# A change to a kernel

A Trainium2 kernel in raw Bass. Each change is traced through the code before it is run; then its result is given, and at the end why.

## The inputs

From the reference program:

~~~python
kernel_name = 'mk_macaron_d1_jaxref_r4_37a46c'
_drawn_inputs = setup_inputs
def setup_inputs(seed: int=0):
    np.random.seed(seed)
    _w = jnp.asarray
    def _L0_attn_setup():
        import jax, jax.numpy as jnp
        import numpy as np
        H = 16
        def _split_heads(t):
            B, N, D = t.shape
            return t.reshape(B, N, H, D // H).transpose(0, 2, 1, 3)
        key = jax.random.key(seed)
        ks = jax.random.split(key, 9)
        B, N, D = (4, 1024, 256)
        mk = lambda k, shape: jax.random.normal(k, shape, dtype=jnp.float32) * 0.02
        return {'x': jax.random.normal(ks[0], (B, N, D), dtype=jnp.float32), 'Wq': mk(ks[1], (D, D)), 'bq': mk(ks[2], (D,)), 'Wk': mk(ks[3], (D, D)), 'bk': mk(ks[4], (D,)), 'Wv': mk(ks[5], (D, D)), 'bv': mk(ks[6], (D,)), 'Wo': mk(ks[7], (D, D)), 'bo': mk(ks[8], (D,))}
    _L0_attn_in = _L0_attn_setup()
    def _L0_ffn_setup():
        import jax, jax.numpy as jnp
        import numpy as np
        E = 8
        K = 2
        CF = 1.25
        key = jax.random.key(seed)
        kx, kr, kg, ku, kd = jax.random.split(key, 5)
        D, F = (256, 1024)
        x = jax.random.normal(kx, (4, 512, D), dtype=jnp.float32)
        router_w = 0.02 * jax.random.normal(kr, (E, D), dtype=jnp.float32)
        wg = jax.random.normal(kg, (E, D, F), dtype=jnp.float32) / np.sqrt(D)
        wu = jax.random.normal(ku, (E, D, F), dtype=jnp.float32) / np.sqrt(D)
        wd = jax.random.normal(kd, (E, F, D), dtype=jnp.float32) / np.sqrt(F)
        return {'x': x, 'router_w': router_w, 'wg': wg, 'wu': wu, 'wd': wd}
    _L0_ffn_in = _L0_ffn_setup()
    _d = {'L0_attn_x': _L0_attn_in['x'], 'L0_attn_Wq': _L0_attn_in['Wq'], 'L0_attn_bq': _L0_attn_in['bq'], 'L0_attn_Wk': _L0_attn_in['Wk'], 'L0_attn_bk': _L0_attn_in['bk'], 'L0_attn_Wv': _L0_attn_in['Wv'], 'L0_attn_bv': _L0_attn_in['bv'], 'L0_attn_Wo': _L0_attn_in['Wo'], 'L0_attn_bo': _L0_attn_in['bo'], 'L0_ffn_router_w': _L0_ffn_in['router_w'], 'L0_ffn_wg': _L0_ffn_in['wg'], 'L0_ffn_wu': _L0_ffn_in['wu'], 'L0_ffn_wd': _L0_ffn_in['wd']}
    _x0 = _d['L0_attn_x']
    _d['L0_attn_x'] = jax.random.normal(jax.random.fold_in(jax.random.key(seed), 1), (4, 2048, 256), dtype=_x0.dtype)
    del _x0
    return _d
def setup_inputs(seed=0):
    import zlib
    import numpy as np
    out = dict(_drawn_inputs(seed))
    spreads = {}
    factors = {'L0_attn_Wq': 26.057,
     'L0_attn_bq': 200.0,
     'L0_attn_Wv': 8.0,
     'L0_attn_bv': 5.917,
     'L0_attn_Wo': 6.276}
    for name, (base, spread) in spreads.items():
        noise = np.random.default_rng([zlib.crc32(name.encode()), seed]).standard_normal(out[name].shape)
        drawn = base * np.exp(spread * noise) if base else spread * noise
        out[name] = jnp.asarray(drawn.astype(out[name].dtype))
    for name, factor in factors.items():
        out[name] = (out[name] * factor).astype(out[name].dtype)
    return out
~~~

## The kernel

This version passes the check below. Parts that the changes do not touch are left out, as marked.

~~~python
import concourse.bass as bass
from concourse import mybir
from contextlib import ExitStack
from collections import namedtuple
def macaron_block(nc, x, wq, bq, wv, bv, wo, bo, router_w, wg, wu, wd, out):
    f32, f16, b16, i32, u32, i16 = (mybir.dt.float32, mybir.dt.float16, mybir.dt.bfloat16,
                               mybir.dt.int32, mybir.dt.uint32, mybir.dt.int16)
    ALU, ACT, AX = mybir.AluOpType, mybir.ActivationFunctionType, mybir.AxisListType
    add, sub, mult = ALU.add, ALU.subtract, ALU.mult
    P = 128
    B, SEQ, D = x.shape
    N = B * SEQ
    E, _, F = wg.shape
    C = int(1.25 * N / E)
    NT = N // P
    KD = D // P
    FT = F // P
    H = 16
    DH = D // H
# ... lines 20 to 23 left out
    ST = C // P
    CH = 4
    CW = C // CH
    HB = 4
    UNITS = FT * CH
    PARTS = ((0,), (1, 2), (3, 4), (5, 6, 7), (8, 9))
    NEEDED_BY = [s * P // CW for s in range(ST)]
    READ_TILL = [((s + 1) * P - 1) // CW for s in range(ST)]
    G4 = 4
# ... lines 33 to 35 left out
    LT = 8
    LP = NT // LT
# ... lines 38 to 57 left out
    with ctx:
# ... lines 59 to 62 left out
        bank = [ctx.enter_context(nc.psum_tensor(f"bank{i}", [P, 512], f32)) for i in range(8)]
# ... lines 64 to 71 left out
        hcols = FT * C
        hid = flat[:, 0:hcols].bitcast(f16).rearrange("p (a f c) -> p a f c", a=2, f=FT)
# ... lines 74 to 106 left out
        v1 = sb("v1", [P, NT], f32)
# ... lines 108 to 116 left out
        digit = sb("digit", [P, 1], f32)
        thr_f = sb("thr_f", [P, 1], f32)
        thr_i = sb("thr_i", [P, 2], i32)
        am4 = sb("am4", [P, 3, 4], f32)
        sc_all = sb("sc_all", [P, E, 6], f32)
        tot = sb("tot", [P, 4], f32)
        pos_a = sb("pos_a", [P, E, NT, 2], b16)
        pos_b = sb("pos_b", [P, E, NT], b16)
        val = sb("val", [P, NT, 2], b16)
        pos_i = sb("pos_i", [P, NT], f32)
        hot_a = sb("hot_a", [P, 2, LT, P], b16)
        hot_b = sb("hot_b", [P, 2, LT, ST], b16)
        hot_v = sb("hot_v", [P, 2, LT, 2, ST], b16)
        id_next = sb("id_next", [P, ST], u32)
        id_cur = sb("id_cur", [P, ST], u32)
        w_next = sb("w_next", [P, ST], f32)
        w_tmp = sb("w_tmp", [P, ST], f32)
        w_fac = sb("w_fac", [P, ST], f32)
        v3 = sb("v3", [P, NT], f32)
        v4 = sb("v4", [P, NT], f32)
        raw_gu = sb("raw_gu", [P, 2, KD * F], f32)
        raw_d = sb("raw_d", [P, KD * F], f32)
        raw = [raw_gu[:, 0, :], raw_gu[:, 1, :], raw_d[:, :]]
        wgu = [sb(f"w16_{m}", [P, 2, KD, F], f16) for m in "gu"]
        wdn = sb("w16_d", [P, 2, FT, D], f16)
        am = sb("am", [P, 3], f32)
        am_top = sb("am_top", [3, 1], f32)
        sc_next = sb("sc_next", [P, 6], f32)
        sc_cur = sb("sc_cur", [P, 6], f32)
        gat_w = sb("gat", [P, ST, RW], f32)
        gat = gat_w[:, :, :].rearrange("p s c -> p (s c)").bitcast(f16).rearrange("p (s c) -> p s c", s=ST)
        xT = sb("xT", [P, 2 * KD, C], f16)
        unit_buf = sb("unit_buf", [P, G4 * 2 * D], f32)
        masks = xn[:, :, :, :].rearrange("p r t d -> p (r t d)").bitcast(b16)[:, 0:CUTS * 4 * P].rearrange(
            "p (k c) -> p k c", k=CUTS)
        key = xn[:, 1, G4 - 1, :].bitcast(i16)
        ties = t1[:, :, :].rearrange("p t e -> p (t e)")
        act_s = unit_buf[:, 0:2 * CW].rearrange("p (b c) -> p b c", b=2)
        h32 = unit_buf[:, 2 * CW:(2 + HB) * CW].rearrange("p (b c) -> p b c", b=HB)
        wq32 = sb("wq32", [P, KD, D], f32)
        wv32 = sb("wv32", [P, KD, D], f32)
        wo32 = sb("wo32", [P, KD, D], f32)
        wq16 = sb("wq16", [P, 2, KD, D], f16)
        bq32 = sb("bq32", [2, D], f32)
        bq_part = kT[0:2, KD * P:KD * P + D].bitcast(f16).rearrange("p (a d) -> p a d", a=2)
        bq16 = sb("bq16", [2, D], f16)
        bq_max = sb("bq_max", [2, 1], f32)
        bq_one = sb("bq_one", [2, P], f16)
        bo_b = sb("bo_b", [P, D], f32)
        bv_p = sb("bv_p", [P, KD], f32)
        same_h = sb("same_h", [P, P], f32)
        sel_h = sb("sel_h", [P, P // DH], f32)
        ones = sb("ones", [P, 1], f16)
        qb = gat[:, :, :].rearrange("p s c -> p (s c)")[:, 0:4 * G4 * D].bitcast(f32).rearrange(
            "p (b t d) -> p b t d", b=2, t=G4)
        ekb = xT[:, :, :].rearrange("p k c -> p (k c)")[:, 0:4 * G4 * D].bitcast(f32).rearrange(
            "p (b t d) -> p b t d", b=2, t=G4)
        qrow = unit_buf[:, :].bitcast(f16).rearrange("p (b t c) -> p b t c", b=2, t=G4)
# ... lines 175 to 181 stand in the diff
        ctm = wT[:, 0:KD * P].rearrange("p (k d) -> p k d", k=KD)
        mbv = kT[:, 0:KD * P].rearrange("p (k d) -> p k d", k=KD)
        m2h = kT[:, :].bitcast(f16).rearrange("p (a k d) -> p a k d", a=2, k=KD)
        zr = sb("zr", [P, KD], f32)
        mx2 = sb("mx2", [P, 5], f32)
        m2_top_s = sb("m2_top_s", [1, 1], f32)
        rw_top = sb("rw_top", [2, 1], f32)
        s_const = sem("constants_ready")
        s_rwld = sem("router_loaded")
        s_boot = sem("boot_steps_dve")
        s_boota = sem("boot_steps_act")
        s_bootpe = sem("boot_steps_pe")
        s_gstep = sem("pool_const_steps")
        s_bootx = sem("boot_scale_steps")
        s_passed = sem("waits_passed")
        s_atw = sem("attention_loaded")
        def ffn_sems(p):
            names = ("loaded kept stat_ready rstd_ready xn_ready hi_ready lo_ready stored0 stored1 turned turned_ok cent_ready "
                     "logit_ready logit_out dstep ex_ready w_ready wt_turned masked signed parts_ready counted cuts_ready ranked "
                     "offset_ready slots_ready back_turned hot_a_ready hot_b_ready hot_v_ready piece_used ids_ready "
                     "raw_g raw_u raw_d amax_ready amax_all scales_ready gu_hi gu_lo d_hi d_lo cur_ready "
                     "g_ready u_ready s_ready h32_ready hhi_ready h_ready d_ready d_out landed added "
                     "wfac_ready").split()
            first = E * "ab".index(p)
            scaled = "ab".index(p)
            only_first = ("loaded", "amax_ready", "amax_all")
            return namedtuple("FfnSems", names + ["first", "scaled"])(
                *(None if scaled and n in only_first else sem(f"{n}_{p}") for n in names), first, scaled)
        class Chain:
            def __init__(self, eng, sm):
                self.eng, self.sm, self.base, self.n = eng, sm, 0, 0
            def mark(self, ins):
                self.n += 1
                return ins.then_inc(self.sm, 1)
            def wait(self):
                self.eng.wait_ge(self.sm, self.base + self.n)
            def step(self, ins):
                self.mark(ins)
                self.wait()
            def enter(self, i, per):
                self.start, self.per = self.base + self.n, per
                self.base, self.n = self.start + i * per, 0
            def leave(self, trips):
                assert self.n == self.per, (self.n, self.per)
                self.base, self.n = self.start + trips * self.per, 0
        gathered = [sem(f"gathered{j}") for j in range(len(PARTS))]
        turned = [sem(f"rows_turned{c}") for c in range(CH)]
        sems = [ffn_sems("a"), ffn_sems("b")]
        at_names = ("x1_in stat rstd xn hi lo q cent ex qs qhi qlo ekhi eklo gt gt_out "
                    "out x2 ctx ctm a m_amax m_max m_scale m_hi m_lo dstep").split()
        at = namedtuple("AttentionSems", at_names)(*(sem(f"at_{n}") for n in at_names))
        x1_first = sem("at_x1_first")
        xt_in = [sem(f"at_rows_turned{r}") for r in range(2)]
        qt_in = [sem(f"at_queries_turned{r}") for r in range(2)]
        block = ctx.enter_context(nc.Block())
        bank16 = [b[:, :].bitcast(f16) for b in bank]
        def settle(eng):
            eng.sem_inc(s_passed, 1)
# ... lines 240 to 242 left out
            ch.step(v.tensor_scalar(s.bitcast(i32), s.bitcast(i32), -1.0, float((254 + WTOP) * ONE), mult, add))
            ch.step(v.tensor_scalar(inv.bitcast(i32), s.bitcast(i32), -1.0, float(254 * ONE), mult, add))
        def raw_src(n):
            pick = (lambda w: w[n:n + 1, :, :]) if isinstance(n, int) else (lambda w: w[bass.ds(n, 1), :, :])
            return [pick(wg).rearrange("o (k p) f -> p (o k) f", p=P),
                    pick(wu).rearrange("o (k p) f -> p (o k) f", p=P),
                    pick(wd).rearrange("o (j p) d -> p (o j) d", p=P)]
        raw_dst = [raw[0].rearrange("p (k f) -> p k f", k=KD),
                   raw[1].rearrange("p (k f) -> p k f", k=KD),
                   raw[2].rearrange("p (j d) -> p j d", j=FT)]
        def halves(m, h):
            if m < 2:
                r = raw_dst[m][:, :, h * F // 2:(h + 1) * F // 2]
                w = wgu[m][:, :, :, h * F // 2:(h + 1) * F // 2]
            else:
                r = raw_dst[2][:, h * FT // 2:(h + 1) * FT // 2, :]
                w = wdn[:, :, h * FT // 2:(h + 1) * FT // 2, :]
            return r, w[:, 0], w[:, 1]
        def bc(ap, axis, n):
            ap = ap.unsqueeze(axis)
            shape = list(ap.shape)
            shape[axis] = n
            return ap.to_broadcast(shape)
        def col(ap, i, n=1):
            return ap[:, i:i + n] if isinstance(i, int) else ap[:, bass.ds(i, n)]
        def wait_for(eng, sm, n):
            if not (isinstance(n, int) and n <= 0):
                eng.wait_ge(sm, n)
        def tiles(ap, t, n):
            return ap[:, t:t + n] if isinstance(t, int) else ap[:, bass.ds(t, n)]
        def batches(eng, body):
            body(-1, range(QUADS))
            body(0, range(QUADS))
            with eng.Fori(0, B - 2) as i:
                body(i + 1, range(QUADS))
            body(B - 1, range(QUADS - 1))
        def quad(b, j):
            b, j = b + j // QUADS, j % QUADS
            return None if isinstance(b, int) and not 0 <= b < B else (b, j)
        def quads(b, j):
            s = j + 1
            return [quad(b, s + n) for n in (3, 2, 1, 0, -1, -1 - QUADS)]
        def nothing(n):
            pass
        def route_part(ap, h):
            return ap[:, 0:PAIR * FIRST] if h == 0 else ap[:, PAIR * FIRST:NT]
        def in_batches(b):
            return not isinstance(b, int) or 0 <= b < B
        at_rows = [rows[:, 0], rows[:, 1]]
        spare_w = wgu[0][:, :, :, :].rearrange("p a k f -> p (a k f)").rearrange("p (b t c) -> p b t c", b=2, t=G4)
        at_rows += [spare_w[:, 0], spare_w[:, 1]]
        at_xt = [xt2[:, :, :, :, :].rearrange("p h t c n -> p (h t) c n"),
                 wgu[1][:, :, :, :].rearrange("p a k f -> p (a k f)")[:, 0:G4 * 2 * D].rearrange(
                     "p (t c n) -> p t c n", t=G4, c=2 * KD)]
        def turned_by(q):
            b, j = q
            return 16 * (QUADS // 2 * b + j // 2 + 1)
        xt2_flat = xt2[:, :, :, :, :].rearrange("p h t c n -> p h (t c n)")
        FIRST = STEPS - 2
# ... lines 302 to 310 stand in the diff
            gs.mark(pool.memset(ident[:, :], 0.0))
            gs.step(pool.memset(ident16[:, :], 0.0))
            for m in (ident, ident16):
                gs.mark(pool.affine_select(out=m[:, :], in_=m[:, :], compare_op=ALU.not_equal, fill=1.0, base=0,
                                           pattern=[[-1, P]], channel_multiplier=1))
            for S in sems:
                for sm, n in ((S.stored0, 16), (S.stored1, 16), (S.turned_ok, 2), (S.lo_ready, 2), (S.logit_out, 1),
                              (S.s_ready, 2), (S.h32_ready, 2), (S.h_ready, HB), (S.d_out, 2), (S.d_ready, 1),
                              (S.piece_used, 2)):
                    pool.sem_inc(sm, n)
            pool.sem_inc(at.x2, 2)
            small = dict(allow_small_or_imprecise_dtypes=True)
            gs.mark(pool.iota(edesc[:, :], [[-1, E]], base=E, channel_multiplier=0, **small))
            gs.step(pool.memset(mhalf[:, :], -0.5))
            gs.mark(pool.iota(slot_a[:, :], [[1, P]], base=0, channel_multiplier=0, **small))
            gs.mark(pool.iota(slot_b[:, :], [[P, ST]], base=P, channel_multiplier=0, **small))
            gs.mark(pool.iota(val[:, :, 0], [[1, NT]], base=1, channel_multiplier=0, **small))
            gs.mark(pool.iota(val[:, :, 1], [[0, NT]], base=0, channel_multiplier=1, **small))
            gs.mark(pool.memset(ones_sq[:, :], 1.0))
            for r in range(ROUNDS):
                gs.mark(pool.iota(cuts_at[:, r, 0:CUTS], [[RADIX ** (ROUNDS - 1 - r), CUTS]],
                                  base=RADIX ** (ROUNDS - 1 - r), channel_multiplier=0, **small))
            gs.step(pool.memset(cuts_at[:, :, CUTS:], 0.0))
            gs.mark(pool.tensor_scalar(cuts_at[:, :, BY_DVE:CUTS], cuts_at[:, :, BY_DVE:CUTS], 0.5, None, sub))
            pool.wait_ge(s_boot, 2)
            for k in range(CUTS):
                gs.mark(pool.tensor_scalar(enough[:, k, :], sel8[:, :], float(C) - (0 if k < BY_DVE else N / 2) - NEVER,
                                           NEVER, mult, add))
            for m, weight in enumerate((1.0, -0.5)):
                gs.mark(pool.tensor_scalar(sel16[:, m, :], sel8[:, :], weight, None, mult))
            gs.step(pool.affine_select(out=before_e[:, :], in_=same_e[:, :], compare_op=ALU.is_gt, fill=0.0, base=0,
                                       pattern=[[1, P]], channel_multiplier=-1))
            pool.sem_inc(s_const, 1)
            def list_piece(S, n, i):
                r, at = i % 2, slice(i * LT, (i + 1) * LT)
                pool.wait_ge(S.hot_b_ready, LP * n + i + 1)
                pool.tensor_tensor(hot_v[:, r], bc(hot_b[:, r], 2, 2), bc(val[:, at, :], 3, ST), mult).then_inc(S.hot_v_ready, 1)
            def gather(S, n):
                pool.wait_ge(S.ids_ready, n + 1)
                settle(pool)
                for j, blocks in enumerate(PARTS):
                    for s in blocks:
                        pool.indirect_dma_start(
                            out=gat_w[:, s, :], out_offset=None, in_=rows_d,
                            in_offset=bass.IndirectOffsetOnAxis(ap=id_next[:, s:s + 1], axis=0),
                            bounds_check=N - 1).then_inc(gathered[j], 16)
            def expert(S, e, dst, last):
                if not last:
                    for i in range(LP):
                        list_piece(S, e + 1, i)
                    gather(S, e + 1)
                for s in range(ST):
                    pool.wait_ge(S.d_out, ST * e + s + 1 + 2)
                    settle(pool)
                    pool.indirect_dma_start(
                        out=dst, out_offset=bass.IndirectOffsetOnAxis(ap=id_cur[:, s:s + 1], axis=0),
                        in_=stage[:, s, :], in_offset=None, bounds_check=N - 1, compute_op=add).then_inc(S.added, 16)
                pool.wait_ge(S.added, 16 * ST * e + 16 * ST)
# ... lines 369 to 419 left out
            def body(b, steps):
                for j in steps:
                    far, ahead, _, now, _, _ = quads(b, j)
                    if ahead:
                        norm_low(*ahead)
# ... lines 425 to 433 left out
        def _(sp):
# ... lines 435 to 463 left out
            def load_raw(S, n):
                src = raw_src(n)
                sp.wait_ge(gathered[-1], 16 * len(PARTS[-1]) * (n + S.first))
                settle(sp)
                for m, (loaded, split) in enumerate(((S.raw_g, S.gu_lo), (S.raw_u, S.gu_lo), (S.raw_d, S.d_lo))):
                    sp.wait_ge(split, n * (4 if m < 2 else 2))
                    sp.dma_start(raw_dst[m], src[m]).then_inc(loaded, 16)
            def turn_rows(S, n, units=None):
                for j, blocks in enumerate(PARTS):
                    sp.wait_ge(gathered[j], 16 * len(blocks) * (n + S.first + 1))
                    settle(sp)
                    for s in blocks:
                        c = NEEDED_BY[s]
                        if units is not None and (s == 0 or READ_TILL[s] > READ_TILL[s - 1]):
                            sp.wait_ge(S.u_ready, units + FT * (READ_TILL[s] + 1))
                            settle(sp)
                        if units is not None and s and NEEDED_BY[s - 1] < c:
                            sp.wait_ge(turned[c - 1], 16 * NEEDED_BY.count(c - 1) * (n + S.first + 1))
                            settle(sp)
                        sp.dma_start_transpose(xT[:, :, s * P:(s + 1) * P], gat[:, s, 0:2 * D]).then_inc(turned[c], 16)
            def experts(S):
# ... lines 485 to 489 left out
                with sp.Fori(0, E - 1) as e:
                    load_raw(S, e + 1)
                    turn_rows(S, e + 1, UNITS * e)
# ... lines 493 to 504 left out
            def keep(q):
                sp.wait_ge(at.x2, 2 * q + 2 + 2)
                settle(sp)
                sp.dma_start(col(o_v, q * G4, G4), col(xs, q * G4, G4)).then_inc(sems[1].kept, 16)
            def turn_x(b, j):
                q = QUADS * b + j
                sp.wait_ge(at.lo, q + 1)
                settle(sp)
                wait_for(sp, at.q, 2 * (q - 1))
                settle(sp)
                sp.dma_start_transpose(at_xt[j % 2].rearrange("p t c n -> p (t c) n"),
                                       at_rows[j].rearrange("p t c -> p (t c)")).then_inc(xt_in[j % 2], 16)
            def turn_q(b, j):
                q = QUADS * b + j
                sp.wait_ge(at.qlo, q + 1)
                settle(sp)
                wait_for(sp, at.out, 2 * (q + 1 - QUADS))
                settle(sp)
                sp.dma_start_transpose(qT[:, G4 * j:G4 * (j + 1)].rearrange("p t c n -> p (t c) n"),
                                       qrow[:, j % 2].rearrange("p t c -> p (t c)")).then_inc(qt_in[j % 2], 16)
            def body(b, steps):
                for j in steps:
                    _, ahead, _, _, past, done = quads(b, j)
# ... lines 528 to 532 left out
                    if ahead:
                        turn_x(*ahead)
# ... lines 535 to 567 left out
        def _(act):
# ... lines 569 to 571 left out
            def ffn_in(S, head, beside):
# ... lines 573 to 576 left out
                def turned(q):
                    for k in range(2):
                        act.wait_ge(S.turned, 2 * q + k + 1)
# ... lines 580 to 585 left out
                def step(i, beside):
                    high(i, 0)
                    turned(2 * i - 1)
# ... lines 589 to 591 left out
                    turned(2 * i)
# ... lines 593 to 600 left out
                turned(0)
# ... lines 602 to 607 left out
                turned(2 * STEPS - 3)
# ... lines 609 to 611 left out
                turned(2 * STEPS - 2)
                turned(2 * STEPS - 1)
# ... lines 614 to 621 left out
            def unit_silu(S, e, u):
                act.wait_ge(S.g_ready, UNITS * e + u + 1)
                act.wait_ge(S.h32_ready, UNITS * e + u + 1)
                act.activation(act_s[:, u % 2, :], bank[u % 2][:, 0:CW], ACT.Silu,
                               scale=sc_cur[:, 3:4]).then_inc(S.s_ready, 1)
            def unit_hi(S, e, u):
                c, f = divmod(u, FT)
                act.wait_ge(S.h32_ready, UNITS * e + u + 1 + 2)
                act.activation(hid[:, 0, f, c * CW:(c + 1) * CW], h32[:, u % HB, :], ACT.Copy).then_inc(S.hhi_ready, 1)
            def expert(S, e, last):
                act.wait_ge(S.cur_ready, e + 1)
                for u in range(UNITS):
# ... lines 634 to 641 left out
                unit_hi(S, e, UNITS - 1)
# ... lines 643 to 650 left out
                    if not last and 0 <= k < 4:
                        if k == 0:
                            act.wait_ge(S.scales_ready, e + 2)
                        if k < 2:
                            act.wait_ge((S.raw_g, S.raw_u)[k], 16 * e + 32)
                        split_hi(k % 2, k // 2, S.gu_hi)
            def ffn(S, head, beside):
                if S is sems[0]:
                    act.wait_ge(s_boot, 6)
                    act.activation(rwh[:, 0, :], rw8[:, :], ACT.Copy, scale=rws[0:E, 0:1]).then_inc(s_boota, 1)
                else:
                    act.wait_ge(at.gt, B * QUADS - 2)
                    act.wait_ge(at.q, 2 * B * QUADS)
                ffn_in(S, head, beside)
                act.wait_ge(S.scales_ready, 1)
                for loaded in (S.raw_g, S.raw_u):
                    act.wait_ge(loaded, 16)
                for k in range(4):
                    split_hi(k % 2, k // 2, S.gu_hi)
                act.wait_ge(S.kept, 16 * (1 if S is sems[0] else B * QUADS))
                with act.Fori(0, E - 1) as e:
                    expert(S, e, False)
                expert(S, E - 1, True)
            def norm_x(b, j):
                q, r = QUADS * b + j, j % 2
                act.wait_ge(at.rstd, 2 * q + 2)
                wait_for(act, at.lo, q - 1)
                for g in range(G4):
                    last = act.activation(xn[:, r, g, :], tiles(xs, G4 * q + g, 1)[:, 0], ACT.Identity,
                                          scale=rstd[:, r, g:g + 1], bias=nmean[:, r, g:g + 1])
                last.then_inc(at.xn, 1)
            def norm_hi(b, j):
                q, r = QUADS * b + j, j % 2
                act.wait_ge(at.xn, q + 1)
                wait_for(act, at.gt, q - 3)
                act.activation(at_rows[j][:, :, 0:D], xn[:, r, :, :], ACT.Copy).then_inc(at.hi, 1)
            def queries_exp(b, j):
                act.wait_ge(at.cent, QUADS * b + j + 1)
                act.activation(qb[:, j % 2], qb[:, j % 2], ACT.Exp, scale=rws[:, 7:8]).then_inc(at.ex, 1)
            def keys_exp(b, j):
                q, r = QUADS * b + j, j % 2
                act.wait_ge(at.qs, q + 1)
                wait_for(act, at.eklo, q - 1)
                wait_for(act, at.gt, q - 1)
                act.activation(ekb[:, r], qb[:, r], ACT.Exp, scale=1.0 / QTOP)
                act.activation(ekrow[:, r, :, 0:D], qb[:, r], ACT.Exp, scale=1.0 / QTOP).then_inc(at.ekhi, 1)
            def queries_hi(b, j):
                q, r = QUADS * b + j, j % 2
                if j >= 2 or not (isinstance(b, int) and b == 0):
                    act.wait_ge(qt_in[r], turned_by((b, j - 2)))
                act.activation(qrow[:, r, :, 0:D], qb[:, r], ACT.Copy).then_inc(at.qhi, 1)
            def m2_hi(m):
                act.wait_ge(at.m_scale, m + 1)
                act.activation(m2h[:, 0], m2f, ACT.Copy, scale=mx2[:, 2:3]).then_inc(at.m_hi, 1)
            def products_out(m):
                act.wait_ge(at.gt, QUADS * (m + 1))
                act.activation(gt_s, bank[4][:, :].rearrange("p (k d) -> p k d", k=KD), ACT.Copy,
                               scale=1.0 / XSCALE).then_inc(at.gt_out, 1)
# ... lines 709 to 719 stand in the diff
                    if now:
                        keys_exp(*now)
                    if j == QUADS - 1 and in_batches(b):
                        products_out(b)
                    if now:
                        queries_hi(*now)
            def attention_end(n):
                if n == -1:
                    products_out(B - 1)
                if n == 3:
                    m2_hi(B - 1)
            ffn(sems[0], 0, nothing)
            act.activation(wq16[:, 0, :, :], wq32[:, :, :], ACT.Copy, scale=rws[:, 1:2])
            act.activation(bq_part[:, 0], bq32[:, :], ACT.Copy, scale=rws[0:2, 1:2]).then_inc(s_boota, 1)
            batches(act, body)
            ffn(sems[1], 1, attention_end)
        @block.vector
        def _(dve):
            bs = Chain(dve, s_boot)
            dve.wait_ge(s_gstep, 4)
            bs.step(dve.tensor_reduce(sel8[:, :], ident[:, :].rearrange("p (t e) -> p e t", e=E), AX.X, add))
            bs.step(dve.tensor_copy(same_e[:, :].rearrange("p (t e) -> p t e", e=E), bc(sel8[:, :], 1, TC)))
            bs.step(dve.memset(rwa[:, :], 0.0))
            dve.wait_ge(s_rwld, 16 * 3)
            bx = Chain(dve, s_bootx)
            bx.mark(dve.tensor_reduce(rwa[:, 1:2], wq32[:, :, :].rearrange("p k d -> p (k d)"), AX.X, ALU.max,
                                      apply_absolute_value=True))
            bx.step(dve.tensor_reduce(bq_max[:, :], bq32[:, :], AX.X, ALU.max, apply_absolute_value=True))
            bx.step(dve.tensor_tensor(rwa[0:2, 1:2], rwa[0:2, 1:2], bq_max[:, :], ALU.max))
            bs.step(dve.tensor_reduce(rwa[0:E, 0:1], rw8[:, :], AX.X, ALU.max, apply_absolute_value=True))
            def router(n):
                if n == 0:
                    dve.wait_ge(s_bootpe, 1)
                    bs.step(dve.tensor_reduce(rw_top[:, :], bank[6][0:2, 0:P], AX.X, ALU.max))
                    dve.wait_ge(s_bootpe, 2)
                    scales(bx, dve, bank[6][:, P:P + 2], rws[:, 0:2], rws[:, 2:4])
                    bs.step(dve.tensor_scalar(rws[:, 6:8], rws[:, 2:4], 1.0 / XSCALE, None, mult))
                if n == 1:
                    dve.wait_ge(s_boota, 1)
                    bs.step(dve.scalar_tensor_tensor(rwh[:, 1, :], rw8[:, :], rws[0:E, 0:1], rwh[:, 0, :], mult, sub))
                if n == 2:
                    dve.wait_ge(s_bootpe, 3)
                    bs.step(dve.tensor_copy(rwT[:, :, :, :].rearrange("p a k e -> p (a k e)"),
                                            bank16[7][:, 0:2 * KD * E]))
            def attention_constants():
                dve.wait_ge(s_boota, 2)
                bs.mark(dve.scalar_tensor_tensor(wq16[:, 1, :, :], wq32[:, :, :], rws[:, 1:2], wq16[:, 0, :, :], mult, sub))
                bs.step(dve.scalar_tensor_tensor(bq_part[:, 1], bq32[:, :], rws[0:2, 1:2], bq_part[:, 0], mult, sub))
                bs.step(dve.tensor_scalar(bq_part[:, 1], bq_part[:, 1], ident[0:2, 1:2], None, mult))
                bs.mark(dve.scalar_tensor_tensor(bq16[:, :], bq_part[:, 0], ident[0:2, 0:1], bq_part[:, 1], mult, add))
                bs.mark(dve.memset(ones[:, :], 1.0))
                bs.mark(dve.memset(bq_one[:, :], XSCALE))
                bs.step(dve.tensor_reduce(sel_h[:, :], ident[:, :].rearrange("p (h d) -> p h d", d=DH), AX.X, add))
                bs.step(dve.tensor_copy(same_h[:, :].rearrange("p (h d) -> p h d", d=DH), bc(sel_h[:, :], 2, DH)))
            def weight_amax(S, m, n, i):
                q = KD * F // 4
                if i == 0:
                    dve.wait_ge((S.raw_g, S.raw_u, S.raw_d)[m], 16 * n + 16)
# ... lines 778 to 795 left out
            def ffn_in(S, ch, wait_x, head, beside):
# ... lines 797 to 801 left out
                def moments(r):
                    ch.wait()
                    settle(dve)
# ... lines 805 to 850 left out
            def route(S, ch):
                def top_two(h):
                    lgs, mask, ex, rest = (route_part(t, h) for t in (lg, top_mask, t1, t3))
                    m1, m2, m3, m4 = (route_part(t, h) for t in (v1, v2, v3, v4))
# ... lines 855 to 952 left out
                dve.wait_ge(S.offset_ready, 2)
                ch.step(dve.tensor_scalar(tot[:, 1:2], bank[2][:, 0:1], HALF, None, add))
                ch.step(dve.scalar_tensor_tensor(rT[:, :], ties[:, :], tot[:, 1:2], rT[:, :], add, mult))
                dve.tensor_tensor(rT[:, :], rT[:, :], kT[:, :], add).then_inc(S.slots_ready, 1)
                weight_scales(S, ch, 0)
                dve.wait_ge(S.back_turned, 1)
                positions(ch, 0, 1)
            def positions(ch, e, n):
                t, p = pos_i[:, :].unsqueeze(2) if n == 1 else t2[:, :, 0:n], pos_b[:, e:e + n, :].rearrange("p e t -> p t e")
                back = bank[5][:, :].rearrange("p (t e) -> p t e", e=E)[:, :, e:e + n]
                ch.step(dve.tensor_scalar(t, back, 1.0 / P, ROUND, mult, add))
                ch.step(dve.tensor_scalar(p, t, ROUND, float(P), sub, mult))
                for twin in range(2):
                    ch.mark(dve.scalar_tensor_tensor(pos_a[:, e:e + n, :, twin].rearrange("p e t -> p t e"), back, HALF, p,
                                                     add, sub))
                ch.wait()
            def list_piece(S, n, i):
                r, at = i % 2, slice(i * LT, (i + 1) * LT)
                pa, pb = col(pos_a[:, :, at, :], n)[:, 0], col(pos_b[:, :, at], n)[:, 0]
                dve.wait_ge(S.piece_used, LP * n + i + 1)
                dve.tensor_tensor(hot_b[:, r], bc(slot_b[:, :], 1, LT), bc(pb, 2, ST),
                                  ALU.is_equal).then_inc(S.hot_b_ready, 1)
                dve.tensor_tensor(hot_a[:, r].rearrange("p t (a x) -> p t a x", x=2), bc(pa, 2, P // 2),
                                  bc(slot_a[:, :].rearrange("p (a x) -> p a x", x=2), 1, LT),
                                  ALU.is_equal).then_inc(S.hot_a_ready, 1)
                if isinstance(n, int) and n == 0:
                    dve.wait_ge(S.hot_b_ready, i + 1)
                    dve.tensor_tensor(hot_v[:, r], bc(hot_b[:, r], 2, 2), bc(val[:, at, :], 3, ST),
                                      mult).then_inc(S.hot_v_ready, 1)
            def list_read(S, ch, n):
                dve.wait_ge(S.piece_used, LP * n + LP + 2)
                ch.step(dve.tensor_scalar(w_tmp[:, :], bank[6][:, 0:ST], 1.0, float(P), ALU.max, mult))
                dve.scalar_tensor_tensor(id_next[:, :], bank[6][:, ST:2 * ST], -float(P), w_tmp[:, :], add,
                                         add).then_inc(S.ids_ready, 1)
                ch.mark(dve.tensor_scalar(w_next[:, :], bank[6][:, 0:ST], 1.0, 0.5 / (HSHIFT * XSCALE), ALU.min, mult))
            def unit(S, e, u):
                dve.wait_ge(S.u_ready, UNITS * e + u + 1)
                dve.wait_ge(S.s_ready, UNITS * e + u + 1 + 2)
                dve.wait_ge(S.h_ready, UNITS * e + u + 1)
                dve.scalar_tensor_tensor(h32[:, u % HB, :], bank[2 + u % 2][:, 0:CW], sc_cur[:, 4:5], act_s[:, u % 2, :],
                                         mult, mult).then_inc(S.h32_ready, 1)
            def unit_lo(S, e, u):
                c, f = divmod(u, FT)
                dve.wait_ge(S.hhi_ready, UNITS * e + u + 1)
                dve.tensor_tensor(hid[:, 1, f, c * CW:(c + 1) * CW], h32[:, u % HB, :],
                                  hid[:, 0, f, c * CW:(c + 1) * CW], sub).then_inc(S.h_ready, 1)
            def expert(S, ch, e, last):
                n = e + 1
                dve.wait_ge(S.scales_ready, e + 1)
                ch.mark(dve.tensor_copy(sc_cur[:, 2:3], sc_next[:, 2:3]))
                ch.mark(dve.tensor_scalar(sc_cur[:, 4:5], sc_next[:, 0:1], HSHIFT, None, mult))
                ch.mark(dve.tensor_scalar(sc_cur[:, 5:6], sc_next[:, 3:4], sc_next[:, 4:5], sc_next[:, 5:6], mult, mult))
                ch.wait()
                dve.tensor_scalar(sc_cur[:, 3:4], sc_next[:, 3:4], 1.0 / XSCALE, None, mult).then_inc(S.cur_ready, 1)
                for u in range(UNITS):
                    unit(S, e, u)
                    if u:
                        unit_lo(S, e, u - 1)
# ... lines 1011 to 1017 stand in the diff
                        dve.scalar_tensor_tensor(w_fac[:, :], kept, sc_cur[:, 5:6], w_next[:, :], mult,
                                                 mult).then_inc(S.wfac_ready, 1)
                    if last:
                        continue
                    if u in AMAX_AT and not S.scaled:
                        m, i = AMAX_AT[u]
# ... lines 1024 to 1030 stand in the diff
                    if not S.scaled:
                        ch.wait()
                        dve.tensor_reduce(am[:, :], am4[:, :, :], AX.X, ALU.max).then_inc(S.amax_ready, 1)
                        weight_top(S, n)
                    weight_scales(S, ch, n)
                    for k in range(4):
                        dve.wait_ge(S.gu_hi, 4 * n + k + 1)
                        split_lo(k % 2, k // 2, S.gu_lo)
            def ffn(S, wait_x, head, beside):
                ch = Chain(dve, S.dstep)
                ffn_in(S, ch, wait_x, head, beside)
                route(S, ch)
                for i in range(LP):
                    list_piece(S, 0, i)
                list_read(S, ch, 0)
                positions(ch, 1, E - 1)
                for k in range(4):
                    dve.wait_ge(S.gu_hi, k + 1)
                    split_lo(k % 2, k // 2, S.gu_lo)
                with dve.Fori(0, E - 1) as e:
                    ch.enter(e, 3 + 1 + 2 + (0 if S.scaled else 12 + 4))
                    expert(S, ch, e, False)
                    ch.leave(E - 1)
                expert(S, ch, E - 1, True)
            ch = Chain(dve, at.dstep)
            def attention_start():
                attention_constants()
                dve.wait_ge(s_atw, 16 * 4)
                for k in range(KD):
                    ch.mark(dve.tensor_scalar(mbv[:, k, :], same_h[:, :], bv_p[:, k:k + 1], None, mult))
                dve.wait_ge(at.a, 1)
                ch.step(dve.tensor_scalar(bvo[:, :, :].rearrange("p k d -> p (k d)"), bank[7][:, :], HS, None, mult))
                ch.mark(dve.scalar_tensor_tensor(bvo[:, :, :], bc(bo_b[:, :], 1, KD), 1.0 / (H * HS), bvo[:, :, :], mult, add))
            def stats(b, j):
                q, r = QUADS * b + j, j % 2
                if isinstance(b, int) and b == 0:
                    dve.wait_ge(x1_first, 16 * min(j + 1, 3))
                elif isinstance(b, int) and b == 1:
                    dve.wait_ge(at.x1_in, 16 * (j + 1))
                elif j == 0:
                    dve.wait_ge(at.x1_in, 16 * 2 * QUADS)
                wait_for(dve, at.xn, q - 1)
                for g in range(G4):
                    ch.mark(dve.bn_stats(bst[:, r, g, :], tiles(xs, G4 * q + g, 1)[:, 0]))
                ch.wait()
                settle(dve)
                for g in range(G4):
                    ch.mark(dve.bn_aggr(mv[:, r, g, :], bst[:, r, g, :]))
                ch.wait()
                dve.tensor_scalar(nmean[:, r, :], mv[:, r, :, 0], -1.0, None, mult)
                dve.tensor_scalar(rstd[:, r, :], mv[:, r, :, 1], EPS, XSCALE ** -2, add, mult).then_inc(at.stat, 1)
            def finish(b, j):
                q = QUADS * b + j
                for k in range(2):
                    dve.wait_ge(at.out, 2 * q + k + 1)
                    settle(dve)
                    x_k = tiles(xs, G4 * q + 2 * k, 2)
                    dve.scalar_tensor_tensor(x_k, bank[6 + k][:, :].rearrange("p (t d) -> p t d", t=2), mx2[:, 4:5],
                                             x_k, mult, add).then_inc(at.x2, 1)
# ... lines 1090 to 1093 left out
            def center(b, j):
                q, q3 = QUADS * b + j, heads_of(j)
                part = [slice(k * 2 * H, (k + 1) * 2 * H) for k in range(2)]
                for k in range(2):
                    dve.wait_ge(at.q, 2 * q + k + 1)
                    ch.mark(dve.tensor_reduce(qmax[:, part[k]], by_head(bank[2 + k][:, :]), AX.X, ALU.max))
                ch.wait()
                wait_for(dve, at.qlo, q - 1)
                for k in range(2):
                    i = dve.tensor_tensor(q3[:, part[k]], by_head(bank[2 + k][:, :]), bc(qmax[:, part[k]], 2, DH), sub)
                i.then_inc(at.cent, 1)
            def sum_heads(b, j):
                dve.wait_ge(at.ex, QUADS * b + j + 1)
                ch.step(dve.tensor_reduce(qsum, heads_of(j), AX.X, add))
            def soften(b, j):
                q3 = heads_of(j)
                ch.step(dve.reciprocal(qsum, qsum))
                dve.scalar_tensor_tensor(q3, q3, HS * QTOP, bc(qsum, 2, DH), mult, mult).then_inc(at.qs, 1)
# ... lines 1112 to 1178 left out
            def x_loaded(i, r):
                first = isinstance(i, int) and i == 0
                dve.wait_ge(sems[0].loaded, 16 * (r + 1 if first else i + 2))
# ... lines 1182 to 1187 left out
        def _(pe):
# ... lines 1189 to 1202 left out
            def ffn_in(S, head, beside):
                def turn(q, r):
                    pe.wait_ge(S.lo_ready, q + 1 + 2)
                    for k in range(2):
# ... lines 1207 to 1212 left out
                        i.then_inc(S.turned, 1)
                def logits(q, r):
                    for k in range(2):
                        pe.wait_ge(S.turned_ok, 2 * q + k + 1 + 2)
                        for t in range(2):
                            o = (r * G4 + 2 * k + t) * E
                            for j, (a, w) in enumerate(HALVES):
# ... lines 1220 to 1286 left out
            def list_piece(S, n, i):
                pe.wait_ge(S.hot_a_ready, LP * n + i + 1)
                pe.wait_ge(S.hot_v_ready, LP * n + i + 1)
                for t in range(LT):
                    last = pe.matmul(bank[6][:, 0:2 * ST], hot_a[:, i % 2, t, :],
                                     hot_v[:, i % 2, t].rearrange("p v s -> p (v s)"),
                                     start=(i == 0 and t == 0), stop=(i == LP - 1 and t == LT - 1))
                last.then_inc(S.piece_used, 1)
            def expert(S, e, last):
                n = e + 1
                for u in range(UNITS):
                    c, f = divmod(u, FT)
                    if f == 0:
                        pe.wait_ge(turned[c], 16 * NEEDED_BY.count(c) * (e + S.first + 1))
                    if u in (0, FT // 2):
                        pe.wait_ge(S.gu_lo, 4 * e + (2 if u == 0 else 4))
                    for m, (free, done) in enumerate(((S.s_ready, S.g_ready), (S.h32_ready, S.u_ready))):
                        pe.wait_ge(free, UNITS * e + u + 1)
                        for j, (a, w) in enumerate(HALVES):
# ... lines 1306 to 1310 left out
                    if not last and u in PE_PIECE_AT:
                        list_piece(S, n, PE_PIECE_AT[u])
                pe.wait_ge(S.d_lo, 2 * e + 2)
                for s in range(ST):
                    pe.wait_ge(S.h_ready, UNITS * e + FT * (READ_TILL[s] + 1) + HB)
                    pe.wait_ge(S.d_out, ST * e + s + 1)
                    for f in range(FT):
                        for j, (a, w) in enumerate(HALVES):
                            mm = pe.matmul(bank[4 + s % 2][:, 0:D], hid[:, a, f, s * P:(s + 1) * P], wdn[:, w, f, :],
                                           start=(f == 0 and j == 0), stop=(f == FT - 1 and j == 2))
# ... lines 1321 to 1325 left out
            def ffn(S, head, beside):
                ffn_in(S, head, beside)
                route(S)
                for i in range(LP):
# ... lines 1330 to 1339 left out
            def queries(b, j, k):
# ... lines 1341 to 1344 left out
                for t in range(2):
                    for n, (a, w) in enumerate(HALVES):
# ... lines 1347 to 1351 left out
            def keys(b, j):
                pe.wait_ge(at.eklo, QUADS * b + j + 1)
                for t in range(G4):
                    for m in range(KD):
                        for n, (a, w) in enumerate(HALVES):
# ... lines 1357 to 1364 left out
            def finish(b, j):
# ... lines 1366 to 1369 left out
                for k in range(2):
                    if j:
                        pe.wait_ge(at.x2, 2 * q + k - 1 + 2)
                    for t in range(2):
                        for n, (a, w) in enumerate(HALVES):
# ... lines 1375 to 1399 left out
            def body(b, steps):
                for j in steps:
                    _, _, turned, _, past, done = quads(b, j)
# ... lines 1403 to 1406 left out
                    if turned:
                        queries(*turned, 0)
                    if j == 0 and in_batches(b - 1):
                        m2_turn(b - 1)
                    if turned:
                        queries(*turned, 1)
# ... lines 1413 to 1458 left out
~~~

## The check

Each version is built for the chip and then run in the instruction-level simulator with its race detector on. The run must end, and the outputs must be finite and agree with the reference within bounds. A version can fail by a data race, a semaphore race, a deadlock, NaN or inf, wrong values, a read of memory that it has not written, or a refusal by the build. The simulator fills memory that was never written with NaN and refuses most reads of bytes that still belong to an earlier tile.

## Change 1, to the kernel above

~~~diff
--- before.py
+++ after.py
@@ -175,7 +175,7 @@
         ekrow = wdn[:, :, :, :].rearrange("p a f d -> p (a f d)").rearrange("p (b t c) -> p b t c", b=2, t=G4)
         qT = raw_gu[:, :, :].rearrange("p m c -> p (m c)").bitcast(f16).rearrange(
             "p (t c n) -> p t c n", t=BT, c=2 * KD)
-        qmax, qsum = v1[:, :], v3[:, :]
+        qmax, qsum = v1[:, :], bank[1][:, 320:320 + G4 * H]
         gt_s = t2[:, :, :].rearrange("p t e -> p (t e)").rearrange("p (k d) -> p k d", k=KD)
         m2f = t3[:, :, :].rearrange("p t e -> p (t e)").rearrange("p (k d) -> p k d", k=KD)
         bvo = rT[:, :].rearrange("p (k d) -> p k d", k=KD)
@@ -302,9 +302,10 @@
         TURN_BANK = (0, 3)
         SPLIT_FROM = 2
         AMAX_TURN, AMAX_SPREAD = 0, 1
-        AMAX_AT = {7 + 2 * k: (k // 4, k % 4) for k in range(12)}
-        PIECE_AT = {6 + 2 * i: i for i in range(LP)}
-        PE_PIECE_AT = {u + 3: i for u, i in PIECE_AT.items()}
+        AMAX_AT = {u: (k // 4, k % 4) for k, u in enumerate((7, 10, 13, *range(16, 25)))}
+        PIECE_AT = {5 + i + i // 2: i for i in range(LP)}
+        PE_PIECE_AT = {u + 2: i for u, i in PIECE_AT.items()}
+        READ_AT = 20
         @block.gpsimd
         def _(pool):
             gs = Chain(pool, s_gstep)
@@ -709,11 +710,10 @@
             def body(b, steps):
                 for j in steps:
                     _, ahead, _, now, _, _ = quads(b, j)
-                    if ahead:
-                        norm_x(*ahead)
                     if now:
                         queries_exp(*now)
                     if ahead:
+                        norm_x(*ahead)
                         norm_hi(*ahead)
                     if j == 0 and in_batches(b - 1):
                         m2_hi(b - 1)
@@ -1011,7 +1011,7 @@
                     if u in (2, 4):
                         dve.wait_ge(S.d_hi, 2 * e + u // 2)
                         split_lo(2, u // 2 - 1, S.d_lo)
-                    if u == UNITS - FT + 1:
+                    if u == 5:
                         dve.wait_ge(S.landed, e + 1)
                         ch.mark(dve.tensor_copy(id_cur[:, :], id_next[:, :]))
                         kept = gat_w[:, :, D + e] if isinstance(e, int) else gat_w[:, :, bass.ds(e + D, 1)][:, :, 0]
@@ -1024,7 +1024,7 @@
                         ch.mark(weight_amax(S, m, n, i))
                     if u in PIECE_AT:
                         list_piece(S, n, PIECE_AT[u])
-                    if u == 26:
+                    if u == READ_AT:
                         list_read(S, ch, n)
                 unit_lo(S, e, UNITS - 1)
                 if not last:
~~~

### Trace

1. Hunks in order.
   - `qsum` moves from SBUF `v3` to PSUM `bank[1][:, 320:384]` (G4*H = 64 fp32 columns).
   - `AMAX_AT` becomes 7, 10, 13, 16..24. `PIECE_AT` becomes 5, 6, 8, 9, 11, 12, 14, 15. `PE_PIECE_AT` adds 2 instead of 3. `READ_AT = 20` is new.
   - ACT issues `queries_exp` before `norm_x`.
   - The block with `landed`, `id_cur`, `kept` and `w_fac` moves from u == 25 (UNITS - FT + 1, with UNITS = 32 and FT = 8) to u == 5.
   - `list_read` moves from u = 26 to u = 20, and with it `ids_ready`.

2. Is `qsum` legal in PSUM? N = 8192, C = 1280, CW = 320, so the experts write `bank[u % 2][:, 0:CW]`, columns 0..319. The slice 320..383 lies inside the 512 columns. All accesses are on VectorE in fp32: `tensor_reduce` writes it, `reciprocal` updates it, and `scalar_tensor_tensor` reads it beside `q3` in SBUF. The Trainium skill allows one PSUM tensor input per VectorE instruction and 4-byte writes, so each operand is legal. The first access is the write in `sum_heads`, through `ch.step`.

3. Does another engine use bank 1 at the same time? Printed attention users are banks 2 and 3 (queries), 4 (products), 6 and 7 (outputs, `bvo`). The remaining PE lines of attention are left out, so bank 1 stays undecided there and carries no verdict.

4. Do the tables keep their counts? `AMAX_AT` has 3 + 9 = 12 entries, all below 32, so `enter(e, 3 + 1 + 2 + 12 + 4)` still matches. Pieces are 8 = LP (NT 64 / 8). In `scaled` the 12 + 4 drop out and 6 remain. The chain count closes.

5. Are the piece buffers reused safely? DVE piece 2 at u = 8 waits `piece_used >= LP*n + 3`; the initial increment of 2 makes that one completed piece. PE runs piece 0 after unit 7. DVE has passed `unit(8)`, so PE is past it. Piece 3 at u = 9 needs piece 1, issued by PE after unit 8. The last PE piece comes after unit 17, and `list_read` at 20 waits `LP*n + LP + 2`. Pool's `hot_v` reuse follows through `hot_b_ready`. No cycle and no overwrite.

6. Does the ACT swap block? `ahead` is s + 2 and `now` is s. `queries_exp(now)` waits `at.cent` for s. `stats(far)`, s + 3, waits `at.xn >= s + 2`, that is, norms through s + 1, issued in the previous trip. No printed wait makes the centre of s depend on the norm of s + 2. The full DVE order is left out; nothing printed closes a cycle.

7. Does u = 5 deadlock on `landed`? In expert e DVE needs `landed >= e + 1`. The increments are left out; the same count was awaited at u = 25. Pool's scatters of e - 1 need `d_out` of e - 1, from PE and ACT work that precedes their units of e. That work needs `h_ready` through the last `unit_lo` of e - 1, already issued by DVE. The printed lines show no cycle.

8. What does the moved block read? `kept = gat_w[:, :, D + e]` covers all ten blocks. `NEEDED_BY` is 0,0,0,1,1,2,2,2,3,3. At u = 25 DVE had passed `u_ready` of unit 25, and PE had waited `turned[3]` at u = 24. Those transposes follow waits on every `gathered[j]`, so all ten blocks had arrived. At u = 5, PE has waited only `turned[0]`: blocks 0, 1, 2, which is `PARTS[0]` and `PARTS[1]`. Parts (3,4), (5,6,7), (8,9) have no printed wait reaching DVE.

9. Could another wait cover them? `load_raw(e + 1)` waits `gathered[-1]` for expert e, but DVE first sees its `raw_g` at u = 7, after the read. `landed` follows scatters of e - 1, issued by Pool after `gather(e)`. By the Trainium skill's account of strongly ordered semaphore writes, a later full count may imply that earlier writes on the same engines landed; whether `landed` carries this, and what gives its first count at e = 0, is in the lines left out. This read is therefore a strong suspicion rather than a closed fault.

10. What does the earlier `ids_ready` release? `list_read` at u = 20 lets Pool run `gather(S, e + 1)`, which waits only `ids_ready >= n + 1` and then writes `gat_w[:, s, :]` for s = 0..9. Besides DVE's read of `kept`, the readers of those bytes are the SP transposes of expert e, `sp.dma_start_transpose(xT[...], gat[:, s, 0:2 * D]).then_inc(turned[c], 16)`.

11. Are those reads finished by then? At u = 20, c = 20 // 8 = 2, so PE has waited `turned[0..2]`: blocks 0..7. Blocks 8 and 9 increment `turned[3]`, which PE first awaits at u = 24. In the old order, `list_read` at 26 followed `u_ready` of unit 26 and thus `turned[3]`. Now the chain DVE u = 20, `ids_ready`, Pool gather contains no `turned[3]`. SP itself waits `turned[c - 1]` up to `turned[2]` only.

12. Does a raw load stand in for it? In the first FFN `raw_g` at u = 7 is issued after the transposes of e on SP, yet the Trainium skill states that completion is not FIFO per issuing engine. In the second FFN, `if u in AMAX_AT and not S.scaled` removes even that wait. `piece_used` reaches back to unit 17 on PE, still short of `turned[3]`. The write of blocks 8 and 9 of `gat_w` is unordered with the transposes that read them.

13. Does the `id_next` overwrite share this gap? The gather of e reads `id_next` columns 8 and 9. In the second FFN, at u = 20, `turned[2]` proves parts through (5,6,7) only; the last part is again covered just by whatever `landed` implies. `id_cur` itself is copied before the overwrite, and `ch.step` on `w_tmp` separates them.

14. Weighing. Counts, operands and piece buffers close. The u = 20 release lost the `turned[3]` wait that protected blocks 8 and 9 of `gat_w`, on every non-last expert. The u = 5 read of `kept` lost the same wait earlier in program order, with `landed` as its only possible cover. Both are accesses to the same SBUF bytes without an order in the printed lines. A data race on `gat_w` is the likeliest first failure; the uncertainty rests in the unseen `landed` lines and in bank 1.

Verdict before the run: it fails with a data race (chance of passing: 30 in 100).

### Result

The version failed with a data race.

~~~text
RaceCondition: Single-core race (core 0)
READ(gat) without proper synchronization with prior op WRITE(gat) that updates gathered2 to 16, but this READ only waited on gathered2 >= 0. The prior op is SDMA packets on SWDGE queue 0 (qPoolDynamic) engines 0,1,2,3,4,5,6,7,8,9,10,11,12,13,14,15 (#3 on engine 0).
Prior Instruction I-159 :  PL DMACopy out=[dt.float32@gat_set+792:[[2640, 128], [1, 264]]] in=[dt.float32@rows_d_set:[[264, 8192], [1, 264]], dt.uint32@id_next_set+3:[[10, 128], [1, 1]], R[Pool_val_8191_157]] queue=qPoolDynamic mode=Copy oob_is_err=True cce_op=AluOpType.bypass single_packet=False ant_dge_precooked=False  update:S[gathered2]+=16
Current Instruction I-3924 : DVE TensorScalarPtr out=[dt.float32@w_fac_set:[[10, 128], [1, 10]]] in=[dt.float32@gat_set:R[DVE_tmp_3929][[2640, 128], [264, 10]], dt.float32@sc_cur_set+5:[[6, 128], [1, 1]], dt.float32@w_next_set:[[10, 128], [1, 10]]] op0=AluOpType.mult reverse0=False op1=AluOpType.mult reverse1=False apply_transpose=False is_tensor_scalar_addr=False is_scalar_tensor_tensor=True is_tensor_tensor_scan=False negate_second_output=False  update:S[wfac_ready_a]++1
~~~

## Trying a fix

Steps 8 and 9 found it: `gathered2` is `PARTS[2]`, offset 792 = 3 * 264 is block 3, and the DVE read is `kept` at u = 5. DVE needs all five `gathered` counts. Step 11's sibling needs `turned[CH - 1]` before `list_read`; in expert 0, where the reported read is, `landed` supplies neither.

~~~diff
--- before.py
+++ after.py
@@ -1014,4 +1014,6 @@
                     if u == 5:
                         dve.wait_ge(S.landed, e + 1)
+                        for j, blocks in enumerate(PARTS):
+                            dve.wait_ge(gathered[j], 16 * len(blocks) * (e + S.first + 1))
                         ch.mark(dve.tensor_copy(id_cur[:, :], id_next[:, :]))
                         kept = gat_w[:, :, D + e] if isinstance(e, int) else gat_w[:, :, bass.ds(e + D, 1)][:, :, 0]
@@ -1026,4 +1028,5 @@
                         list_piece(S, n, PIECE_AT[u])
                     if u == READ_AT:
+                        dve.wait_ge(turned[CH - 1], 16 * NEEDED_BY.count(CH - 1) * (e + S.first + 1))
                         list_read(S, ch, n)
                 unit_lo(S, e, UNITS - 1)
~~~

The five full counts order `kept`, and the later overwrite of `id_next`, after gather e. The `turned[3]` count orders gather e + 1 after the transposes of blocks 8 and 9. Both counts come from work queued during the previous expert or before the loop, so no cycle shows. The next increments follow through `ids_ready`. Remaining risks are unseen users of bank 1, waits in left-out lines and registers for the loop-valued counts. Chance of passing: 77 in 100.

The patched version passed the check.

The patched version passed the simulator's check and was not run on a chip. It cures the reported race. Two of the five counts were already held: at unit 5 `turned[0]` covers parts 0 and 1, so at most parts 2, 3 and 4 needed new waits, and the message shows the need for part 2 only. That `landed` carries no `turned[3]` was a guess at left-out lines, and the `turned` hunk was not tested alone. In the first FFN the `gat_w` overwrite did not need that hunk, because the wait for `raw_g` at unit 7 already orders the transposes' reads; only in the second FFN is no such wait printed. `list_read` may now be held for blocks 8 and 9.

## Why change 1 failed

The rule that decides the case is in the message, and the Trainium skill supports it: DMA data is known to have landed only at the full semaphore count.

Before the change, PE's wait for `turned[3]` at unit 24 reached DVE through `u_ready` at unit 25. SP had waited for every `gathered[j]` before the last transposes, so that one wait covered all ten blocks.

A chip could read stale `kept` values and so would be exposed too; not run.

The trace in hindsight. The forecast before the first run was right, and step 8 decided it. Step 9 rested on left-out `landed` lines; the result settles that `landed` does not cover part 2 at that read. Step 3 left bank 1 open; the patched version keeps `qsum` there, which settles it for the simulator only.

Step 12 is wrong to reject `raw_g` in the first FFN. Within one ring a later packet's write comes after an earlier packet's read. The load of `raw_g` follows the transposes on SP's queue and, with 128 partitions, runs on all 16 engines, so its full count at unit 7 means that the transposes have finished reading blocks 8 and 9. Completion that is not FIFO does not leave those reads open. Step 14 therefore goes too far where it calls the overwrite unordered on every non-last expert; for the second FFN the suspicion stands on the printed lines.

Step 14 set the unit-20 release beside the unit-5 read; the message names the latter. The second suspected fault, the overwrite of blocks 8 and 9 and of `id_next`, was not reported, so the runs do not decide it. The patched version closes it in any case: its `turned[3]` wait precedes `list_read`, and its `gathered` waits precede the overwrite of `id_next`.

To carry over. When a read of a buffer filled by several DMAs moves earlier, list which parts' semaphores the reader has reached, directly or through another engine, at the new place. For a step whose signal lets that buffer be refilled, list in the same way which of its readers are known to have finished.
